# A change to a kernel

A Trainium2 kernel in Tile. Each change is traced through the code before it is run; then its result is given, and at the end why.

## The inputs

From the reference program:

~~~python
kernel_name = 'mk_adaln_attn_ffn_d1_seqx_r4_95f5b3'
~~~

The reference program's inputs, by name, type and shape:

~~~text
x: float32 [64, 64, 256]
condB_deltat: float32 [64]
itok_B_0_2: int32 [64]
L0_cond_amplitudes: float32 [64]
L0_cond_frequencies: float32 [64]
L0_attn_W_qkv: float32 [768, 256]
L0_attn_W_o: float32 [256, 256]
L0_attn_log_gamma: float32 [16]
L0_cond2_W1: float32 [256, 64]
L0_cond2_b1: float32 [64]
L0_cond2_v: float32 [64]
L0_ffn_clip_x: float32 [1]
L0_ffn_clip_down: float32 [1]
L0_ffn_w_gate: float32 [704, 256]
L0_ffn_w_up: float32 [704, 256]
L0_ffn_w_down: float32 [256, 704]
~~~

## The kernel

This version passes the check below. Parts that the changes do not touch are left out, as marked.

~~~python
import math
from contextlib import ExitStack
import concourse.bass as bass
import concourse.tile as tile
from concourse import mybir, bass_isa
from concourse.masks import make_identity
from concourse._compat import with_exitstack
F32 = mybir.dt.float32
BF16 = mybir.dt.bfloat16
I32 = mybir.dt.int32
I8 = mybir.dt.int8
I16 = mybir.dt.int16
AF = mybir.ActivationFunctionType
ALU = mybir.AluOpType
AX = mybir.AxisListType
P = 128
NEG = -1e30
QMAX = 127.0
LN_EPS = 1e-5
MAGIC = 12582912.0
@with_exitstack
def adaln_attn_ffn(
# ... lines 23 to 25 left out
    delta: bass.AP,
    itok: bass.AP,
    amp: bass.AP,
    freq: bass.AP,
    w_qkv: bass.AP,
    w_o: bass.AP,
    log_gamma: bass.AP,
    w1: bass.AP,
    b1: bass.AP,
# ... lines 35 to 41 left out
):
    nc = tc.nc
    B, S, D = x.shape
    NH = log_gamma.shape[0]
    E = D // NH
    A = w1.shape[1]
    FF = w_gate.shape[0]
    assert (S, D, E, A) == (64, 256, 16, 64)
    NT = B * S
    NN = NT // P
    GT = 4
    GW = GT * P
    GB = GW // S
    NG = NN // GT
    NPR = NH // 2
    NC = (FF + P - 1) // P
    LAST = FF - (NC - 1) * P
    xt = x.rearrange("b s d -> (b s) d").rearrange("(g t p) d -> g p t d", t=GT, p=P)
    ot = out.rearrange("b s d -> (b s) d").rearrange("(g t p) d -> g p t d", t=GT, p=P)
    const = ctx.enter_context(tc.tile_pool(name="const", bufs=1))
    big = ctx.enter_context(tc.tile_pool(name="big", bufs=1))
    xg = [
        const.tile([P, GT, D], F32, tag=f"x{g}", name=f"x{g}") for g in range(NG)
    ]
    def c32(name, *free):
        return const.tile([P, *free], F32, name=name)
    ident, identb = c32("ident", P), const.tile([P, P], BF16, name="identb")
    w1s, b1s, vb = c32("w1s", 2, A), c32("b1s", 1), c32("vb", P)
    clips, csig = c32("clips", 2), c32("csig", 2)
    hm = c32("hm", 2)
    pre, post, cloze = c32("pre", S), c32("post", S), c32("cloze", S)
    cs, sel, cnt = c32("cs", 2, NN), c32("sel", 3, NN), c32("cnt", NN)
    gam = c32("gam", 4, 2, 2 * S)
    wqT, wkT, wvT, woT = (c32(n, 2, D) for n in ("wqT", "wkT", "wvT", "woT"))
    wgT = const.tile([P, 2, FF], BF16, name="wgT")
    wuT = const.tile([P, 2, FF], BF16, name="wuT")
    wdT = const.tile([P, NC + 1, D], BF16, name="wdT")
    wscale = const.tile([P, 2, NC], F32, name="wscale")
    wdq = const.tile([P, 2, (NC + 1) * P], BF16, name="wdq")
    sd = const.tile([P, 2], F32, name="sd")
    dsc = const.tile([P, D], F32, name="dsc")
    def act_scale(cols, k, scale, inv, pt):
        mx = const.tile([P, 1], F32, name=f"mx{k}")
        nc.vector.tensor_reduce(mx, cols, AX.X, ALU.max)
        allmx = const.tile([P, 1], F32, name=f"allmx{k}")
        nc.tensor.transpose(pt, mx.to_broadcast([P, P]), ident)
        nc.vector.tensor_reduce(allmx, pt, AX.X, ALU.max)
        nc.vector.tensor_scalar(
            scale, allmx, csig[:, k : k + 1], 1.0 / QMAX, ALU.mult, ALU.mult
        )
        nc.vector.reciprocal(inv, scale)
    def busy(dst, n):
        for _ in range(n):
            nc.tensor.matmul(
                dst, wgT[:, 0, 0:P], wgT[:, 0, 0 : dst.shape[-1]], start=True, stop=True
            )
    with ExitStack() as actx:
        pool = actx.enter_context(tc.tile_pool(name="att", bufs=2))
        ps = actx.enter_context(
            tc.tile_pool(name="att_ps", bufs=4, space=bass.MemoryType.PSUM)
        )
        ps_sc = actx.enter_context(
            tc.tile_pool(name="att_sc", bufs=4, space=bass.MemoryType.PSUM)
# ... lines 105 to 115 left out
        pool_a = big.tile([P, 5, 2, GW], F32, tag="last", name="pooled_a")
        pool_b = big.tile([P, NG - 5, 2, GW], F32, name="pooled_b")
        pooled = [pool_a[:, g] if g < 5 else pool_b[:, g - 5] for g in range(NG)]
        xam = big.tile([P, 2 * NG + 2], F32, name="xam")
        spare = [False]
        def bank(name):
            if spare[0]:
                t = ps_sc.tile([P, 2, 2, 2 * S], F32, tag="sc", name=name)
                return t.rearrange("p i f c -> p (i f c)")
            return ps.tile([P, 512], F32, tag="bank", name=name)
        T = {}
        def scale_ys(g):
            if g == 0:
                ys = pool.tile([P, GT, D], F32, tag="ys", name="ys_0", bufs=1)
                for t in range(GT):
                    nc.scalar.activation(
                        ys[:, t], xg[0][:, t], AF.Copy, scale=cs[:, 1, t : t + 1]
                    )
                T["ys", g] = ys
                return
            tn = slice(g * GT, (g + 1) * GT)
            ys = pool.tile([P, GT, D], F32, tag="ys", name=f"ys_{g}", bufs=1)
            nc.gpsimd.tensor_tensor(
                ys, xg[g], cs[:, 1, tn].unsqueeze(2).to_broadcast([P, GT, D]), ALU.mult
            )
            T["ys", g] = ys
        def rotate(g, ts=range(GT)):
            xs, ys = xg[g], T["ys", g]
            if ts[0] == 0:
                xr = pool.tile([P, GT, D], F32, tag="xr", name=f"xr_{g}", bufs=1)
                T["xr", g] = xr
            else:
                xr = T["xr", g]
            if ts[-1] == GT - 1:
                del T["ys", g]
            for t in ts:
                c = cs[:, 0, g * GT + t : g * GT + t + 1]
                nc.vector.scalar_tensor_tensor(
                    xr[:, t, 0:P], xs[:, t, 0:P], c, ys[:, t, P:D], ALU.mult, ALU.subtract
                )
                nc.vector.scalar_tensor_tensor(
                    xr[:, t, P:D], xs[:, t, P:D], c, ys[:, t, 0:P], ALU.mult, ALU.add
                )
        def transposed_pair(g, u):
            dst = pool.tile([P, 2, GW], F32, tag="xT", name=f"x2T_{g}_{u}")
            pt = bank(f"px2T_{g}_{u}")
            for kc in range(2):
                for k in range(2):
                    nc.tensor.transpose(
                        pt[:, (2 * kc + k) * P : (2 * kc + k + 1) * P],
                        xg[g][:, 2 * u + k, kc * P : (kc + 1) * P],
# ... lines 167 to 173 left out
        def transposed(src, g, name):
            dst = pool.tile([P, 2, GW], F32, tag="xT", name=f"{name}_{g}")
            for kc in range(2):
                pt = bank(f"p{name}_{g}_{kc}")
                for t in range(GT):
                    nc.tensor.transpose(
                        pt[:, t * P : (t + 1) * P], src[:, t, kc * P : (kc + 1) * P], ident
                    )
                nc.scalar.copy(dst[:, kc, :], pt)
            return dst
        def by_token(g, r, w, name, between=None):
            xT = T["xT", g]
            pk = bank(f"{name}_{g}_{r}")
            for i in range(2):
                t = 2 * r + i
                for kc in range(2):
                    nc.tensor.matmul(
                        pk[:, i * D : (i + 1) * D],
                        xT[:, kc, t * P : (t + 1) * P],
                        w[:, kc, :],
                        start=(kc == 0),
                        stop=(kc == 1),
                    )
                if i == 0 and between:
                    between()
            return pk
        def keys(g, first=None, between=None):
            ssq = pool.tile([P, GT * NH], F32, tag="ssq", name=f"ssq_{g}")
            pks = []
            for r in range(2):
                pk = first if r == 0 and first else by_token(g, r, wkT, "pk")
                sq = pool.tile([P, 512], F32, tag="sq", name=f"sq_{g}_{r}")
                nc.scalar.activation(sq, pk, AF.Square)
                nc.vector.tensor_reduce(
                    ssq[:, r * 2 * NH : (r + 1) * 2 * NH],
                    sq.rearrange("p (h e) -> p h e", e=E),
                    AX.X,
                    ALU.add,
                )
                pks.append(pk)
                if r == 0 and between:
                    between()
            T["pk", g] = pks, ssq
        lneps = const.tile([P, 1], F32, name="lneps")
        def key_root(g):
            root = pool.tile([P, GT * NH], F32, tag="root", name=f"root_{g}")
            nc.scalar.activation(root, T["pk", g][1], AF.Sqrt, scale=1.0 / E, bias=lneps)
            T["root", g] = root
        def key_norm(g):
            pks, ssq = T.pop(("pk", g))
            var = pool.tile([P, GT * NH], F32, tag="var", name=f"var_{g}")
            nc.vector.tensor_scalar(var, ssq, 1.0 / E, LN_EPS, ALU.mult, ALU.add)
            root = T.pop(("root", g))
            r0 = pool.tile([P, GT * NH], F32, tag="r0", name=f"r0_{g}")
            nc.vector.reciprocal(r0, root)
            r1 = pool.tile([P, GT * NH], F32, tag="r1", name=f"r1_{g}")
            nc.vector.tensor_mul(r1, r0, r0)
            nc.vector.tensor_mul(r1, r1, var)
            nc.vector.tensor_scalar(r1, r1, -0.5, 1.5, ALU.mult, ALU.add)
            nc.vector.tensor_mul(r1, r1, r0)
            kn = pool.tile([P, GT, D], F32, tag="kn", name=f"kn_{g}", bufs=1)
            for r in range(2):
                nc.vector.tensor_tensor(
                    kn[:, 2 * r : 2 * r + 2, :].rearrange("p t (h e) -> p (t h) e", e=E),
                    pks[r].rearrange("p (h e) -> p h e", e=E),
                    r1[:, r * 2 * NH : (r + 1) * 2 * NH]
                    .unsqueeze(2)
                    .to_broadcast([P, 2 * NH, E]),
                    ALU.mult,
                )
            T["kn", g] = kn
        def keys_transposed(g):
            kn = T.pop(("kn", g))
            kT = pool.tile([P, 2, GW], F32, tag="kT", name=f"kT_{g}")
            for hf in range(2):
                pt = bank(f"pkT_{g}_{hf}")
                for t in range(GT):
                    nc.tensor.transpose(
                        pt[:, t * P : (t + 1) * P], kn[:, t, hf * P : (hf + 1) * P], ident
                    )
                nc.scalar.copy(kT[:, hf, :], pt)
            T["kT", g] = kT
        def queries(g):
            xT = T["xT", g]
            qbd = pool.tile([P, 2, GB, 2, S], F32, tag="qbd", name=f"qbd_{g}")
            for hf in range(2):
                pq = bank(f"pq_{g}_{hf}")
                for kc in range(2):
                    nc.tensor.matmul(
                        pq,
                        wqT[:, kc, hf * P : (hf + 1) * P],
# ... lines 265 to 268 left out
                for k in range(2):
                    nc.scalar.activation(
                        qbd[:, hf, :, k, :],
                        pq.rearrange("p (b s) -> p b s", s=S),
                        AF.Copy,
                        scale=hm[:, k : k + 1],
                    )
            T["qbd", g] = qbd
        def values(g):
            v = pool.tile([P, GT, D], F32, tag="v", name=f"v_{g}")
            for r in range(2):
                pv = by_token(g, r, wvT, "pv")
                nc.scalar.copy(
                    v[:, 2 * r : 2 * r + 2, :].rearrange("p t d -> p (t d)"), pv
                )
            T["v", g] = v
            del T["xT", g]
        def scores(g, r):
            qbd, kT = T["qbd", g], T["kT", g]
            banks = [
                ps_sc.tile([P, 2, 2, 2 * S], F32, tag="sc", name=f"psc_{g}_{r}_{p}")
                for p in range(4)
            ]
            for i in range(2):
                for hf in range(2):
                    for p in range(4):
                        rows = slice(32 * p, 32 * p + 32)
                        for k in range(2):
                            b = 4 * r + 2 * i + k
                            nc.tensor.matmul(
                                banks[p][k * S : (k + 1) * S, i, hf, :],
                                kT[rows, hf, b * S : (b + 1) * S],
                                qbd[rows, hf, b].rearrange("p k t -> p (k t)"),
                                start=True,
                                stop=True,
                            )
            T["psc", g, r] = banks
        def decay(g, r, on_pool=()):
            banks = T.pop(("psc", g, r))
            at = pool.tile([P, 4, 2, 2, 2, S], F32, tag="at", name=f"at_{g}_{r}")
            for p in range(4):
                dst = at[:, p].rearrange("p i f k t -> p i (f k t)")
                scores = banks[p].rearrange("p i f c -> p i (f c)")
                by = (
                    gam[:, p]
                    .rearrange("p f c -> p (f c)")
                    .unsqueeze(1)
                    .to_broadcast([P, 2, 4 * S])
                )
                if p in on_pool:
                    nc.scalar.copy(dst, scores)
                    nc.gpsimd.tensor_tensor(dst, dst, by, ALU.mult)
                else:
                    nc.vector.tensor_tensor(dst, scores, by, ALU.mult)
            T["at", g, r] = at
        def weighted(g, r):
# ... lines 325 to 329 left out
            for i in range(2):
                for hf in range(2):
                    for p in range(4):
                        for k in range(2):
                            half = slice(k * S, (k + 1) * S)
                            pair = hf * 4 + p
                            nc.tensor.matmul(
                                pys[k][32 * p : 32 * p + 32, i, hf, :],
                                v[half, 2 * r + i, pair * 2 * E : (pair + 1) * 2 * E],
# ... lines 339 to 343 left out
        def diagonal(g, r):
            pys = T.pop(("py", g, r))
            yT = pool.tile([P, 2, 2, 2, S], F32, tag="yT", name=f"yT_{g}_{r}")
            for k in range(2):
                y = yT.rearrange("p i f k t -> p (i f) k t")[:, :, k, :]
                q = pys[k].rearrange("p i f c -> p (i f) c")
                nc.scalar.activation(y, q[:, :, 0:S], AF.Copy, scale=hm[:, 0:1])
                nc.vector.scalar_tensor_tensor(
                    y, q[:, :, S : 2 * S], hm[:, 1:2], y, ALU.mult, ALU.add
                )
            T["yT", g, r] = yT
        def output(g, r):
            yT = T.pop(("yT", g, r))
            po = bank(f"po_{g}_{r}")
            for i in range(2):
                for hf in range(2):
                    nc.tensor.matmul(
                        po[:, i * D : (i + 1) * D],
                        yT[:, i, hf].rearrange("p k t -> p (k t)"),
# ... lines 363 to 367 left out
        def residual(g, r):
            xr = xg[g][:, 2 * r : 2 * r + 2, :].rearrange("p t d -> p (t d)")
            nc.vector.tensor_tensor(xr, T.pop(("po", g, r)), xr, ALU.add)
            if r and g < NG // 2:
                nc.sync.dma_start(out=ot[g], in_=xg[g])
        def mask_bias(g):
            tn = slice(g * GT, (g + 1) * GT)
            bias = pool.tile([P, GT, S], F32, tag="bias", name=f"bias_{g}")
            tmp = pool.tile([P, GT, S], F32, tag="biast", name=f"biast_{g}", bufs=1)
            for i, m in enumerate((pre, post, cloze)):
                dst = bias if i == 0 else tmp
                nc.gpsimd.tensor_tensor(
                    dst,
                    m.unsqueeze(1).to_broadcast([P, GT, S]),
                    sel[:, i, tn].unsqueeze(2).to_broadcast([P, GT, S]),
                    ALU.mult,
                )
                if i:
                    nc.gpsimd.tensor_tensor(bias, bias, tmp, ALU.add)
            T["bias", g] = bias
        both = (0, 1)
        def span(us):
            return slice(us[0], us[-1] + 1), slice(2 * us[0], 2 * us[-1] + 2)
        def hidden(g, us=both):
            pu, _ = span(us)
            pa = bank(f"pa_{g}_{us[0]}")[:, 0 : len(us) * P]
            x2v = T.pop(("x2T", g, us)).rearrange("p c (u k l) -> p c k u l", k=2, l=P)
            for kc in range(2):
                for k in range(2):
                    nc.tensor.matmul(
                        pa[k * A : (k + 1) * A, :],
                        w1s[:, kc, :],
# ... lines 400 to 403 left out
            th = pool.tile([P, 2 * P], F32, tag="th", name=f"th_{g}_{us[0]}")
# ... lines 405 to 407 left out
        def token_scores(g, us=both):
            psr = bank(f"psr_{g}_{us[0]}")[:, 0 : len(us) * P]
            nc.tensor.matmul(psr, vb, T.pop(("th", g, us)), start=True, stop=True)
            T["psr", g, us] = psr
        def token_scores_by_pair(g):
            psr = bank(f"psr_{g}")[:, 0 : 2 * P]
            for u in both:
                nc.tensor.matmul(
                    psr[:, u * P : (u + 1) * P],
                    vb,
                    T.pop(("th", g, (u,))),
                    start=True,
                    stop=True,
                )
            T["psr", g, both] = psr
        def softmax_shift(g, us=both, by=nc.vector):
# ... lines 424 to 426 left out
            if ms is None:
                ms = pool.tile([P, GT, S], F32, tag="ms", name=f"ms_{g}")
                T["ms", g] = ms
            ms = ms[:, pt]
            nc.vector.tensor_tensor(
                ms,
                T.pop(("psr", g, us)).rearrange("p (t l) -> p t l", l=S),
                T["bias", g][:, pt],
                ALU.add,
            )
            mx = pool.tile([P, GT], F32, tag="mx", name=f"mx_{g}_{us[0]}")[:, 0:n]
            nc.vector.tensor_reduce(mx, ms, AX.X, ALU.max)
            by.tensor_tensor(
                ms, ms, mx.unsqueeze(2).to_broadcast([P, n, S]), ALU.subtract
            )
        def softmax_power(g, us=both):
            ms = T["ms", g][:, span(us)[1]]
            nc.scalar.activation(ms, ms, AF.Exp)
        def softmax_exp(g, us=both):
            softmax_shift(g, us)
            softmax_power(g, us)
        def softmax_div(g, us=both, by=nc.vector):
# ... lines 449 to 451 left out
            ssum = pool.tile([P, GT], F32, tag="ssum", name=f"ssum_{g}_{us[0]}")[:, 0:n]
            nc.vector.tensor_reduce(ssum, ms, AX.X, ALU.add)
            rs = pool.tile([P, GT], F32, tag="rs", name=f"rs_{g}_{us[0]}")[:, 0:n]
            c = g * GT + 2 * us[0]
            nc.vector.tensor_mul(rs, ssum, cnt[:, c : c + n])
            nc.vector.reciprocal(rs, rs)
            by.tensor_tensor(
                ms, ms, rs.unsqueeze(2).to_broadcast([P, n, S]), ALU.mult
            )
        def weights_transposed(g, us=both, by_act=False):
# ... lines 462 to 464 left out
            for i, u in enumerate(us):
                nc.tensor.transpose(pp[:, i * P : (i + 1) * P], msv[:, u, :], ident)
            pT = pool.tile([P, GT, S], F32, tag="pT", name=f"pT_{g}_{us[0]}")
            pTv = pT[:, pt].rearrange("p t j -> p (t j)")
# ... lines 469 to 473 left out
        def pooling(g, us=both, kcs=(0, 1)):
# ... lines 475 to 482 left out
            for kc in kcs:
                for t in range(2 * us[0], 2 * us[-1] + 2):
                    for dh in range(2):
                        cols = slice(kc * P + dh * 64, kc * P + (dh + 1) * 64)
                        for k in range(2):
                            half = slice(k * S, (k + 1) * S)
                            nc.tensor.matmul(
                                pls[k][dh * 64 : (dh + 1) * 64, kc, t, :],
                                xs[half, t, cols],
# ... lines 492 to 495 left out
        def pooling_half(g, kc):
# ... lines 497 to 503 left out
            for t in range(GT):
                for dh in range(2):
                    cols = slice(kc * P + dh * 64, kc * P + (dh + 1) * 64)
                    for k in range(2):
                        half = slice(k * S, (k + 1) * S)
                        nc.tensor.matmul(
                            pls[k][dh * 64 : (dh + 1) * 64, t, :],
                            xs[half, t, cols],
# ... lines 512 to 516 left out
        def maxima_half(g, kc):
            for k in range(2):
                col = 2 * g + k if kc == 0 else 2 * NG + k
                nc.vector.tensor_reduce(
                    xam[:, col : col + 1],
                    T["plh", g, kc][k],
                    AX.XY,
                    ALU.max,
                    apply_absolute_value=True,
                )
        def copies_half(g, kc):
            pv = pooled[g].rearrange("p c (t k j) -> p c t k j", k=2, j=S)
            for k in range(2):
                nc.scalar.copy(pv[:, kc, :, k, :], T["plh", g, kc][k])
        def pooled_copies(g, us=both, ks=(0, 1)):
            pls, pt = T["pl", g, us], span(us)[1]
            pv = pooled[g].rearrange("p c (t k j) -> p c t k j", k=2, j=S)
            for k in ks:
                nc.scalar.copy(pv[:, :, pt, k, :], pls[k][:, :, pt])
        def pooled_maxima(g, us=both, from_copies=False):
            pls, pt = T["pl", g, us], span(us)[1]
            pv = pooled[g].rearrange("p c (t k j) -> p c t k j", k=2, j=S)
            for k in range(2):
                col = 2 * g + k if us[0] == 0 else 2 * NG + k
                nc.vector.tensor_reduce(
                    xam[:, col : col + 1],
                    pv[:, :, pt, k, :] if from_copies else pls[k][:, :, pt],
                    AX.XYZ,
                    ALU.max,
                    apply_absolute_value=True,
                )
        def pooling_out(g, us=both):
            pooled_copies(g, us)
            pooled_maxima(g, us, from_copies=True)
            del T["pl", g, us]
        with tc.tile_pool(name="prep", bufs=1) as prep:
            V = nc.vector
            def p32(name, *free):
                return prep.tile([P, *free], F32, name=name)
            lgb = p32("lgb", NH)
            row3 = prep.tile([1, 3, S], F32, name="row3")
            assert B == S
            tib = prep.tile([P, B], I32, name="tib")
            wq_nat, wo_nat = p32("wq_nat", 6, D), p32("wo_nat", 2, D)
            v1s = p32("v1s", 1)
            wqv = w_qkv.rearrange("(c p) d -> p c d", p=P)
            nc.scalar.dma_start(out=row3[:, 0], in_=delta.unsqueeze(0))
            nc.sync.dma_start(out=row3[:, 1], in_=freq.unsqueeze(0))
            nc.scalar.dma_start(out=row3[:, 2], in_=amp.unsqueeze(0))
            nc.sync.dma_start(out=xg[0][:, 0:2], in_=xt[0][:, 0:2])
            for c in (0, 2, 4):
                nc.sync.dma_start(out=wq_nat[:, c : c + 2, :], in_=wqv[:, c : c + 2, :])
                if c == 2:
                    nc.sync.dma_start(out=xg[0][:, 2:4], in_=xt[0][:, 2:4])
            nc.sync.dma_start(out=wo_nat, in_=w_o.rearrange("(c p) d -> p c d", p=P))
            nc.sync.dma_start(out=tib, in_=itok.partition_broadcast(P))
            nc.sync.dma_start(out=xg[1], in_=xt[1])
            nc.sync.dma_start(out=w1s, in_=w1.rearrange("(c p) a -> p c a", p=P))
            for k in range(2):
                rows = slice(k * A, (k + 1) * A)
                nc.sync.dma_start(out=b1s[rows], in_=b1.rearrange("(a o) -> a o", o=1))
                nc.sync.dma_start(out=v1s[rows], in_=v1.rearrange("(a o) -> a o", o=1))
            nc.sync.dma_start(out=clips[:, 0:1], in_=clip_x.partition_broadcast(P))
            nc.sync.dma_start(out=clips[:, 1:2], in_=clip_down.partition_broadcast(P))
            for g in range(2, NG):
                nc.sync.dma_start(out=xg[g], in_=xt[g])
            ones, col, sq32 = p32("ones", P), p32("col", P), p32("sq32", 32)
            row, tok = p32("row", 1), p32("tok", 1)
            V.memset(ones, 1.0)
            idle = bank("idle_0")
            def idle_0(n):
                for _ in range(n):
                    nc.tensor.matmul(idle[:, 0:P], ones, ones, start=True, stop=True)
            idle_0(3)
            rows_f, rows_a = bank("rows_f"), bank("rows_a")
            for i, rows in ((1, rows_f), (2, rows_a)):
                for k in range(2):
                    half = rows[k * S : (k + 1) * S]
                    dl = row3[:, 0].rearrange("o (n k) -> o k n", k=2)[:, k]
                    for dst, col_of, row_of in (
                        (half[:, 1 : 1 + NN], ones[0:1, 0:S], dl),
                        (half[:, 0:1], row3[:, i], ones[0:1, 0:1]),
                    ):
                        nc.tensor.matmul(dst, col_of, row_of, start=True, stop=True)
            idle_0(2)
            V.tensor_tensor_scan(col, ones, ones, -1.0, ALU.mult, ALU.add)
            V.transpose(sq32, col[:, 0:32])
            for k in range(P // 32):
                rows = slice(32 * k, 32 * (k + 1))
                V.tensor_scalar_add(row[rows], sq32[rows, 0:1], 32.0 * k)
            V.tensor_scalar(ident, col, row, None, ALU.is_equal)
            V.memset(lneps, LN_EPS)
            halfpi = p32("halfpi", 1)
            V.memset(halfpi, math.pi / 2.0)
            center, cb, rb = p32("center", P), p32("cb", P), p32("rb", 1)
            def block(dst, src):
                V.tensor_scalar(
                    dst, src, -(E - 1) / 2.0, 1.0 / E, ALU.add, ALU.mult
                )
                V.tensor_scalar(dst, dst, MAGIC, MAGIC, ALU.add, ALU.subtract)
            block(cb, col)
            nc.scalar.preload_act_table_set("natural_log_exp_and_others")
            nc.scalar.dma_start(out=lgb, in_=log_gamma.partition_broadcast(P))
            ang, turns, aabs = (p32(n, NN) for n in ("ang", "turns", "aabs"))
            lna, adt, sc = p32("lna", 1), p32("adt", NN), p32("sc", 2, NN)
            nc.scalar.activation(lna, rows_a[:, 0:1], AF.Ln)
            nc.scalar.activation(adt, rows_a[:, 1 : 1 + NN], AF.Exp, scale=lna)
            V.tensor_scalar_mul(ang, rows_f[:, 1 : 1 + NN], rows_f[:, 0:1])
            V.tensor_scalar(turns, ang, 1.0 / (2.0 * math.pi), MAGIC, ALU.mult, ALU.add)
            V.tensor_scalar_sub(turns, turns, MAGIC)
            c1 = 6.28125
            c2 = math.floor((2.0 * math.pi - c1) * 2.0**21) / 2.0**21
            c3 = 2.0 * math.pi - c1 - c2
            for part in (c1, c2, c3):
                V.scalar_tensor_tensor(ang, turns, -part, ang, ALU.mult, ALU.add)
            lim = 3.1415925
            V.tensor_scalar(ang, ang, lim, -lim, ALU.min, ALU.max)
            V.scalar_tensor_tensor(aabs, ang, -1.0, ang, ALU.mult, ALU.max)
            nc.scalar.activation(sc[:, 1, :], ang, AF.Sin)
            nc.scalar.activation(sc[:, 0, :], aabs, AF.Sin, bias=halfpi, scale=-1.0)
            block(rb, row)
            V.tensor_scalar(cb, cb, rb, 1.0 / E, ALU.is_equal, ALU.mult)
            V.tensor_sub(center, ident, cb)
            for k in (1, 0):
                V.tensor_mul(cs[:, k, :], sc[:, k, :], adt)
            def turn(dst, src, by, c):
                pt = bank(f"pw_{dst.name}")
                for kc in range(2):
                    for i in range(2):
                        nc.tensor.matmul(
                            pt[:, kc * D + i * P : kc * D + (i + 1) * P],
                            src[:, c + i, kc * P : (kc + 1) * P],
                            by,
                            start=True,
                            stop=True,
                        )
                return dst.rearrange("p c d -> p (c d)"), pt
            def turned(*args):
                spare[0] = True
                w, pt = turn(*args)
                spare[0] = False
                return w, pt
            def first_transposed(u):
                pt = bank(f"pxT_0_{u}")
                for kc in range(2):
                    for k in range(2):
                        nc.tensor.transpose(
                            pt[:, (2 * kc + k) * P : (2 * kc + k + 1) * P],
                            xr0[:, 2 * u + k, kc * P : (kc + 1) * P],
                            ident,
                        )
                nc.scalar.copy(
                    T["xT", 0][:, :, u * 2 * P : (u + 1) * 2 * P],
                    pt.rearrange("p (c l) -> p c l", c=2),
                )
            scale_ys(0)
            w, pt = turned(wqT, wq_nat, ident, 0)
            wk, ptk = turned(wkT, wq_nat, center, 2)
            rotate(0, range(2))
            gneg, gexp, gln, lgam = (
                p32(n, NH) for n in ("gneg", "gexp", "gln", "lgam")
            )
            V.scalar_tensor_tensor(gneg, lgb, -1.0, lgb, ALU.mult, ALU.min)
            for k in range(2):
                rows = slice(k * S, (k + 1) * S)
                V.tensor_scalar_add(tok[rows], row[rows], -float(k * S))
            V.tensor_copy(wk, ptk)
            rotate(0, range(2, GT))
            xr0 = T.pop(("xr", 0))
            T["xT", 0] = pool.tile([P, 2, GW], F32, tag="xT", name="xT_0")
            first_transposed(0)
            idle_0(1)
            nc.scalar.preload_act_table_set("natural_log_exp_and_others")
            nc.scalar.activation(gexp, gneg, AF.Exp)
            nc.scalar.activation(gln, gexp, AF.Ln, bias=1.0)
            pk0 = by_token(0, 0, wkT, "pk", lambda: first_transposed(1))
            V.tensor_copy(w, pt)
            V.tensor_scalar(hm[:, 0:1], sq32[:, 0:1], float(E), None, ALU.is_lt)
            V.tensor_scalar(hm[:, 1:2], hm[:, 0:1], -1.0, 1.0, ALU.mult, ALU.add)
            lag, npre = p32("lag", S), p32("npre", 2)
            V.tensor_scalar(lag, col[:, 0:S], tok, 0.0, ALU.subtract, ALU.max)
            V.scalar_tensor_tensor(lgam, lgb, 0.0, gln, ALU.min, ALU.subtract)
            for hf in range(2):
                V.tensor_tensor(
                    gam[:, :, hf, :].rearrange("p a (k t) -> p a k t", k=2),
                    lag.unsqueeze(1).unsqueeze(1).to_broadcast([P, 4, 2, S]),
                    lgam[:, hf * NPR : (hf + 1) * NPR]
                    .rearrange("p (a k) -> p a k", k=2)
                    .unsqueeze(3)
                    .to_broadcast([P, 4, 2, S]),
                    ALU.mult,
                )
            scale_ys(1)
            def powers_masks():
                nc.scalar.activation(gam, gam, AF.Exp)
                for k in range(2):
                    gk = gam[k * S : (k + 1) * S].rearrange("p a b (k t) -> p (a b k) t", k=2)
                    nc.gpsimd.affine_select(
                        out=gk, in_=gk, compare_op=ALU.is_ge, fill=0.0, base=0,
                        pattern=[[0, NH], [1, S]], channel_multiplier=-1,
                    )
                for m, op in ((pre, ALU.is_gt), (post, ALU.is_lt), (cloze, ALU.is_equal)):
                    V.tensor_scalar(m, col[:, 0:S], tok, NEG, op, ALU.mult)
                V.tensor_scalar_add(npre[:, 0:1], tok, 1.0)
                V.tensor_scalar(npre[:, 1:2], tok, -1.0, float(S), ALU.mult, ALU.add)
                V.tensor_copy(identb, ident)
                V.memset(vb, 0.0)
            keys(0, pk0, powers_masks)
            tf = p32("tf", NN)
            for k in range(2):
                rows = slice(k * S, (k + 1) * S)
                V.tensor_copy(
                    tf[rows].rearrange("p (u k) -> p u k", k=2),
                    tib[rows].rearrange("p (u c k) -> p u c k", c=2, k=2)[:, :, k, :],
                )
            V.tensor_single_scalar(sel[:, 0, :], tf, 0.0, ALU.is_equal)
            V.tensor_single_scalar(sel[:, 1, :], tf, 1.0, ALU.is_equal)
            V.tensor_add(sel[:, 2, :], sel[:, 0, :], sel[:, 1, :])
            w, pt = turned(wvT, wq_nat, ident, 4)
            nc.scalar.copy(w, pt)
            key_root(0)
            queries(0)
            w, pt = turned(woT, wo_nat, ident, 0)
            key_norm(0)
            for k in range(2):
                half = slice(k * A, (k + 1) * A)
                V.tensor_scalar_mul(vb[half, half], ones[half, half], v1s[half])
            V.tensor_copy(w, pt)
            V.tensor_scalar(sel[:, 2, :], sel[:, 2, :], -1.0, 1.0, ALU.mult, ALU.add)
            V.tensor_scalar_mul(cnt, sel[:, 2, :], float(S - 1))
            for k in range(2):
                V.scalar_tensor_tensor(
                    cnt, sel[:, k, :], npre[:, k : k + 1], cnt, ALU.mult, ALU.add
                )
            rotate(1)
            scale_ys(2)
            values(0)
            keys_transposed(0)
        wprep = actx.enter_context(tc.tile_pool(name="wprep", bufs=1))
        full = (NC - 1) * P
        wnat, wint = [], []
        for j, w in enumerate((w_gate, w_up)):
            nat = wprep.tile([P, NC, D], F32, name=f"wnat_{j}")
            nc.sync.dma_start(
                out=nat[:, 0 : NC - 1, :],
                in_=w[0:full, :].rearrange("(c p) d -> p c d", p=P),
            )
            for k in range(2):
                nc.sync.dma_start(
                    out=nat[k * LAST : (k + 1) * LAST, NC - 1, :], in_=w[full:, :]
                )
            wnat.append(nat)
        nat = wprep.tile([P, 2, FF], F32, name="wnat_d")
        nc.sync.dma_start(out=nat, in_=w_down.rearrange("(c p) i -> p c i", p=P))
        wnat.append(nat)
        wscales = [wscale[:, 0, :], wscale[:, 1, :], sd]
        winv = wprep.tile([P, 3, NC], F32, name="winv")
        w8 = [
            wprep.tile(list(nat.shape), I8, tag="w8", name=f"w8_{j}")
            for j, nat in enumerate(wnat)
        ]
        def weight_scale(j):
            n = NC if j < 2 else 2
            sc = wscales[j]
            nc.vector.tensor_reduce(
                sc, wnat[j], AX.X, ALU.max, apply_absolute_value=True
            )
            nc.vector.tensor_scalar_mul(sc, sc, 1.0 / QMAX)
            nc.vector.reciprocal(winv[:, j, :n], sc)
        def weight_round(j):
            for i in range(NC if j < 2 else 2):
                nc.scalar.activation(
                    w8[j][:, i, :], wnat[j][:, i, :], AF.Copy, scale=winv[:, j, i : i + 1]
                )
        def weight_widen(j):
            if j < 2:
                q = wprep.tile([P, NC, D], BF16, tag="wq", name=f"wq_{j}")
                nc.vector.tensor_copy(q, w8[j])
            else:
                q = wdq
                nc.vector.tensor_copy(q[:, :, 0:FF], w8[j])
                nc.vector.memset(q[:, :, FF : FF + P], 0.0)
                nc.vector.tensor_copy(q[:, :, FF + P :], q[:, :, full:FF])
            wint.append(q)
        def weight_transpose(j):
            q = wint[j]
            for c in range(NC):
                n = P if c < NC - 1 else LAST
                nc.sync.dma_start_transpose(
                    out=(wgT, wuT)[j][:, :, c * P : c * P + n], in_=q[:n, c, :]
                )
        for step in range(1, NG):
# ... lines 809 to 816 left out
            if p + 1 < NG:
                rotate(p + 1)
                if p + 2 < NG:
                    scale_ys(p + 2)
# ... lines 821 to 905 left out
        warm = const.tile([P, 1], F32, name="warm")
        nc.scalar.activation(warm, hm[:, 0:1], AF.Silu)
        pooled_maxima(q)
        pooling_half(a, 0)
# ... lines 910 to 922 left out
        sx = const.tile([P, 1], F32, name="sx")
        rx = const.tile([P, 1], F32, name="rx")
        act_scale(xam, 0, sx, rx, pmx0)
        busy(idle, 6)
    with ExitStack() as fctx:
        fp = fctx.enter_context(tc.tile_pool(name="ffn", bufs=1))
        assert 2 * LAST == P
        NP = NG // 2
        NF = 2 * (NC - 1)
        ps_f = ctx.enter_context(ExitStack())
        fw = ps_f.enter_context(tc.tile_pool(name="ffnw", bufs=2))
        ps_g = ps_f.enter_context(
            tc.tile_pool(name="ps_g", bufs=2, space=bass.MemoryType.PSUM)
        )
        xq = fp.tile([P, 2, NT], BF16, name="xq")
        hT = [
            (fp if j < NP - 1 else big).tile(
# ... lines 940 to 943 left out
        ham = fp.tile([P, NP * NC + 1], F32, name="ham")
# ... lines 945 to 955 left out
        wsx = fp.tile([P, 2, NC], F32, name="wsx")
        def to_int16(dst, src, inv, by_dve=False):
            if by_dve:
                nc.vector.tensor_scalar_mul(dst.bitcast(I16), src, inv)
            else:
                nc.scalar.activation(dst.bitcast(I16), src, AF.Copy, scale=inv)
        def clipped(dst):
            nc.vector.tensor_scalar(
                dst, dst.bitcast(I16), QMAX, -QMAX - 1.0, ALU.min, ALU.max
            )
        def integers(dst, src, inv, by_dve=False):
            to_int16(dst, src, inv, by_dve)
            clipped(dst)
        def first_tokens(g, kc):
            return xq[:, kc, g * GW : (g + 1) * GW], pooled[g][:, kc]
# ... lines 971 to 976 left out
        CHUNKS = (
# ... lines 978 to 985 left out
        STEPS = """
# ... lines 987 to 996 left out
        def step(what, i):
            if what == "t":
                x8s[i] = fw.tile([P, 2, GW], I8, tag="x8", name=f"x8_{i}")
# ... lines 1000 to 1005 left out
            wide = c < NC - 1
            ns = slice(ks[0], ks[-1] + 1) if wide else slice(0, 1)
            if what in "gu":
                w = wgT if what == "g" else wuT
                dst = ps_g.tile([P, 2, GW], F32, tag=f"p{what}", name=f"p{what}_{i}")
                for kc in range(2):
                    for k in ks:
                        g = 2 * j + k
                        nc.tensor.matmul(
                            dst[:, k, :] if wide else dst[k * LAST : (k + 1) * LAST, 0, :],
                            w[:, kc, c * P : min((c + 1) * P, FF)],
                            xq[:, kc, g * GW : (g + 1) * GW],
                            start=(kc == 0),
# ... lines 1019 to 1021 left out
            elif what == "s":
                gates[i] = fw.tile([P, 2, GW], F32, tag="gate", name=f"gate_{i}", bufs=3)
# ... lines 1024 to 1027 left out
            elif what == "c":
                ups[i] = fw.tile([P, 2, GW], F32, tag="up", name=f"up_{i}")
# ... lines 1030 to 1032 left out
            elif what == "p":
                hs[i] = hT[j][:, 2 * c + ns.start : 2 * c + ns.stop, :]
                if on_pool:
                    nc.gpsimd.tensor_tensor(hs[i], gates.pop(i), ups.pop(i), ALU.mult)
                else:
                    nc.vector.scalar_tensor_tensor(
                        hs[i], pgu.pop(("u", i)), wsx[:, 1, c : c + 1], gates.pop(i),
                        ALU.mult, ALU.mult,
                    )
            else:
                nc.vector.tensor_reduce(
                    ham[:, i : i + 1], hs.pop(i), AX.XY, ALU.max, apply_absolute_value=True
                )
        for s in STEPS.split():
            step(s[0], int(s[1:]))
        assert not (pgu or gates or ups or x8s or hs)
        for hc in range(2):
            pw = ps_g.tile([P, 2, 2 * GW], BF16, tag="pg", name=f"pwd_{hc}")
            for c in range(NC + 1):
                nc.tensor.transpose(
                    pw[:, 0, c * P : (c + 1) * P], wdq[:, hc, c * P : (c + 1) * P], identb
                )
# ... lines 1055 to 1058 left out
        pd = ps_g.tile([P, 2, GW], F32, tag="pu", name="pd")
        for hc in range(2):
            nc.tensor.transpose(
                pd[:, 0, hc * P : (hc + 1) * P],
                sd[:, hc : hc + 1].to_broadcast([P, P]),
# ... lines 1064 to 1066 left out
        idle = ps_g.tile([P, 2, GW], F32, tag="pg", name="idle")
        busy(idle[:, 0, :], 4)
        ps_f.close()
        fw = fctx.enter_context(tc.tile_pool(name="ffnd", bufs=2))
        ps_d = fctx.enter_context(
            tc.tile_pool(name="ps_d", bufs=4, space=bass.MemoryType.PSUM)
        )
        sh = fp.tile([P, 1], F32, name="sh")
        rh = fp.tile([P, 1], F32, name="rh")
        pmx = ps_d.tile([P, P], F32, tag="pmx", name="pmx_1", bufs=1)
        act_scale(ham[:, 0:nham], 1, sh, rh, pmx)
        busy(ps_d.tile([P, GW], F32, tag="idle", name="idle_f", bufs=1), 8)
        hq = {}
        def quantize(g):
            j, k = divmod(g, 2)
            if k == 0:
                hq[j] = fw.tile([P, NF + 1, GW], BF16, tag="hq", name=f"hq_{j}")
            rows = slice(k, NF + 1 - k, 2)
            at = 0
            for n in (1, 1, 2) if g == 0 else (2, 2) if g == NG - 1 else (4,):
                cols = slice(at * P, (at + n) * P)
                at += n
                dst, h = hq[j][:, rows, cols], hT[j][:, rows, cols]
                if g == NG - 1:
                    h8 = fw.tile([P, NC - 1, 2 * P], I8, tag="h8", name=f"h8_{at}", bufs=1)
# ... lines 1092 to 1100 left out
        def down(g):
# ... lines 1102 to 1105 left out
            for r in range(2):
                tiles = slice(2 * r, 2 * r + 2)
                for n in (1, 1) if g == NG - 1 and r else (2,):
                    pdn = ps_d.tile([P, n, D], F32, tag="pdn", name=f"pdn_{g}_{at}")
                    for i in range(n):
                        tok = slice((at + i) * P, (at + i + 1) * P)
                        for c in range(NC):
                            last = c == NC - 1
                            nc.tensor.matmul(
                                pdn[:, i, :],
                                hq[j][:, NF if last else 2 * c + k, tok],
                                wdT[:, c + k if last else c, :],
                                start=(c == 0),
                                stop=(c == NC - 1),
                            )
                    some = slice(at, at + n)
                    at += n
                    y, by = (
                        (res[:, some], nc.gpsimd) if g < NG - 1 else (pdn, nc.vector)
                    )
                    nc.vector.tensor_tensor(
                        y, pdn, dsc.unsqueeze(1).to_broadcast([P, n, D]), ALU.mult
                    )
                    if plain:
                        xr = xg[g][:, some, :]
                        by.tensor_tensor(xr, y, xr, ALU.add)
                        nc.sync.dma_start(out=ot[g][:, some, :], in_=xr)
            if not plain:
                nc.gpsimd.dma_start(out=ot[g], in_=res, accum_op=ALU.add)
        for g in range(NG + 1):
            if g < NG:
# ... lines 1137 to 1142 left out
_INS = [
# ... lines 1144 to 1160 left out
def kernel(**inputs):
# ... lines 1162 to 1166 left out
    for name in _INS:
        a = _np.ascontiguousarray(inputs[name])
        arrays[f"in_{name}_dram"] = a
        args.append(
            nc.dram_tensor(
# ... lines 1172 to 1175 left out
    args.append(nc.dram_tensor("out_0_dram", shape, F32, kind="ExternalOutput").ap())
# ... lines 1177 to 1181 left out
~~~

## The check

Each version is built for the chip and then run in the instruction-level simulator with its race detector on. The run must end, and the outputs must be finite and agree with the reference within bounds. A version can fail by a data race, a semaphore race, a deadlock, NaN or inf, wrong values, a read of memory that it has not written, or a refusal by the build. The simulator fills memory that was never written with NaN and refuses most reads of bytes that still belong to an earlier tile. Tile gives a tile its slot at its first write; tiles of one tag take their slots in the order in which the code first writes them, while other ready work may be reordered; a deadlock over slots is found when the kernel is built.

## Change 1, to the kernel above

~~~diff
--- before.py
+++ after.py
@@ -553,10 +553,11 @@
             V = nc.vector
             def p32(name, *free):
                 return prep.tile([P, *free], F32, name=name)
-            lgb = p32("lgb", NH)
+            lmin, lgr = p32("lmin", NH), prep.tile([1, NH], F32, name="lgr")
             row3 = prep.tile([1, 3, S], F32, name="row3")
             assert B == S
-            tib = prep.tile([P, B], I32, name="tib")
+            tir = prep.tile([1, B], I32, name="tir")
+            tfr = prep.tile([1, B], F32, name="tfr")
             wq_nat, wo_nat = p32("wq_nat", 6, D), p32("wo_nat", 2, D)
             v1s = p32("v1s", 1)
             wqv = w_qkv.rearrange("(c p) d -> p c d", p=P)
@@ -569,7 +570,6 @@
                 if c == 2:
                     nc.sync.dma_start(out=xg[0][:, 2:4], in_=xt[0][:, 2:4])
             nc.sync.dma_start(out=wo_nat, in_=w_o.rearrange("(c p) d -> p c d", p=P))
-            nc.sync.dma_start(out=tib, in_=itok.partition_broadcast(P))
             nc.sync.dma_start(out=xg[1], in_=xt[1])
             nc.sync.dma_start(out=w1s, in_=w1.rearrange("(c p) a -> p c a", p=P))
             for k in range(2):
@@ -599,6 +599,8 @@
                     ):
                         nc.tensor.matmul(dst, col_of, row_of, start=True, stop=True)
             idle_0(2)
+            rows_g = rows_f[:, S : S + NH]
+            nc.tensor.matmul(rows_g, ones[0:1, :], lgr, start=True, stop=True)
             V.tensor_tensor_scan(col, ones, ones, -1.0, ALU.mult, ALU.add)
             V.transpose(sq32, col[:, 0:32])
             for k in range(P // 32):
@@ -616,7 +618,8 @@
                 V.tensor_scalar(dst, dst, MAGIC, MAGIC, ALU.add, ALU.subtract)
             block(cb, col)
             nc.scalar.preload_act_table_set("natural_log_exp_and_others")
-            nc.scalar.dma_start(out=lgb, in_=log_gamma.partition_broadcast(P))
+            nc.scalar.dma_start(out=lgr, in_=log_gamma.unsqueeze(0))
+            nc.scalar.dma_start(out=tir, in_=itok.unsqueeze(0))
             ang, turns, aabs = (p32(n, NN) for n in ("ang", "turns", "aabs"))
             lna, adt, sc = p32("lna", 1), p32("adt", NN), p32("sc", 2, NN)
             nc.scalar.activation(lna, rows_a[:, 0:1], AF.Ln)
@@ -676,26 +679,35 @@
             gneg, gexp, gln, lgam = (
                 p32(n, NH) for n in ("gneg", "gexp", "gln", "lgam")
             )
-            V.scalar_tensor_tensor(gneg, lgb, -1.0, lgb, ALU.mult, ALU.min)
+            V.tensor_copy(tfr, tir)
+            V.tensor_scalar(lmin, rows_g, 0.0, None, ALU.min)
+            V.scalar_tensor_tensor(gneg, lmin, 2.0, rows_g, ALU.mult, ALU.subtract)
+            V.tensor_copy(wk, ptk)
+            rotate(0, range(2, GT))
             for k in range(2):
                 rows = slice(k * S, (k + 1) * S)
                 V.tensor_scalar_add(tok[rows], row[rows], -float(k * S))
-            V.tensor_copy(wk, ptk)
-            rotate(0, range(2, GT))
+            lag, npre = p32("lag", S), p32("npre", 2)
+            V.tensor_scalar(lag, col[:, 0:S], tok, 0.0, ALU.subtract, ALU.max)
             xr0 = T.pop(("xr", 0))
             T["xT", 0] = pool.tile([P, 2, GW], F32, tag="xT", name="xT_0")
             first_transposed(0)
+            rows_t = rows_a[:, S : S + B]
+            nc.tensor.matmul(rows_t, ones[0:1, :], tfr, start=True, stop=True)
             idle_0(1)
             nc.scalar.preload_act_table_set("natural_log_exp_and_others")
             nc.scalar.activation(gexp, gneg, AF.Exp)
             nc.scalar.activation(gln, gexp, AF.Ln, bias=1.0)
             pk0 = by_token(0, 0, wkT, "pk", lambda: first_transposed(1))
             V.tensor_copy(w, pt)
-            V.tensor_scalar(hm[:, 0:1], sq32[:, 0:1], float(E), None, ALU.is_lt)
-            V.tensor_scalar(hm[:, 1:2], hm[:, 0:1], -1.0, 1.0, ALU.mult, ALU.add)
-            lag, npre = p32("lag", S), p32("npre", 2)
-            V.tensor_scalar(lag, col[:, 0:S], tok, 0.0, ALU.subtract, ALU.max)
-            V.scalar_tensor_tensor(lgam, lgb, 0.0, gln, ALU.min, ALU.subtract)
+            tf = p32("tf", NN)
+            for k in range(2):
+                rows = slice(k * S, (k + 1) * S)
+                V.tensor_copy(
+                    tf[rows].rearrange("p (u k) -> p u k", k=2),
+                    rows_t[rows].rearrange("p (u c k) -> p u c k", c=2, k=2)[:, :, k, :],
+                )
+            V.tensor_sub(lgam, lmin, gln)
             for hf in range(2):
                 V.tensor_tensor(
                     gam[:, :, hf, :].rearrange("p a (k t) -> p a k t", k=2),
@@ -707,6 +719,8 @@
                     ALU.mult,
                 )
             scale_ys(1)
+            V.tensor_scalar(hm[:, 0:1], sq32[:, 0:1], float(E), None, ALU.is_lt)
+            V.tensor_scalar(hm[:, 1:2], hm[:, 0:1], -1.0, 1.0, ALU.mult, ALU.add)
             def powers_masks():
                 nc.scalar.activation(gam, gam, AF.Exp)
                 for k in range(2):
@@ -722,13 +736,6 @@
                 V.tensor_copy(identb, ident)
                 V.memset(vb, 0.0)
             keys(0, pk0, powers_masks)
-            tf = p32("tf", NN)
-            for k in range(2):
-                rows = slice(k * S, (k + 1) * S)
-                V.tensor_copy(
-                    tf[rows].rearrange("p (u k) -> p u k", k=2),
-                    tib[rows].rearrange("p (u c k) -> p u c k", c=2, k=2)[:, :, k, :],
-                )
             V.tensor_single_scalar(sel[:, 0, :], tf, 0.0, ALU.is_equal)
             V.tensor_single_scalar(sel[:, 1, :], tf, 1.0, ALU.is_equal)
             V.tensor_add(sel[:, 2, :], sel[:, 0, :], sel[:, 1, :])
~~~

### Trace

1. Hunks, in order.
 - Declarations: `lgb` [P, NH] gives way to `lmin` [P, NH] and `lgr` [1, NH]. `tib` [P, B] I32 gives way to `tir` [1, B] I32 and `tfr` [1, B] F32. All sit in pool `prep`, bufs=1, each under its own tag.
 - The broadcast load of `itok` into `tib` on the sync queue is removed.
 - After `idle_0(2)`: `rows_g = rows_f[:, S : S + NH]` and a matmul into it from `ones[0:1, :]` and `lgr`.
 - After `preload_act_table_set`: the broadcast load of `lgb` becomes a one-row load of `lgr`, and a one-row load of `tir` is added on the scalar queue.
 - `tfr`, `lmin` and `gneg` are computed on Vector. The `wk` copy and the second `rotate` move above the `tok` loop, and `lag` and `npre` move up.
 - After `first_transposed(0)`: a matmul of `tfr` into `rows_t = rows_a[:, S : S + B]`.
 - `tf` is now copied from `rows_t`, before `keys`, and `lgam` becomes `lmin - gln`.
 - `hm` moves below `scale_ys(1)`, and the old `tf` block is removed.

2. Shapes. S = 64, and `assert B == S` gives B = 64. NT = 4096, so NN = 32, NG = 8 and GW = 512. E = 16 with D = 256 gives NH = 16. `rows_f` is a [128, 512] fp32 bank. Its earlier columns in use are 0 and 1 to 32, and `rows_g` is columns 64 to 79. `rows_t` is columns 64 to 127 of `rows_a`. Everything is in bounds and no columns are shared.

3. Does the `start=True` of the new matmul damage the earlier columns of `rows_f`? The Trainium skill's PSUM page says that such a matmul clears written-bits over the bank and not data, and nothing accumulates onto columns 0 to 32 afterwards. Their values stay. The same holds for `rows_a`.

4. Who writes `lgr` before the matmul reads it? The reader is `nc.tensor.matmul(rows_g, ones[0:1, :], lgr, start=True, stop=True)`, placed straight after `idle_0(2)` and before `V.tensor_tensor_scan(col, ones, ones, ...)`.
 The only writer is `nc.scalar.dma_start(out=lgr, in_=log_gamma.unsqueeze(0))`. It stands after the scan, the `ident` build, `block(cb, col)` and the table preload. In the code's order the read comes first.

5. Could another line fill `lgr` earlier under that name? The early scalar loads are `row3[:, 0]` and `row3[:, 2]`, and the sync loads fill `row3[:, 1]`, `xg`, `wq_nat`, `wo_nat`, `w1s`, `b1s`, `v1s` and `clips`. None names `lgr`, and no memset touches it. `lgr` has a tag of its own, so no other tile supplies its bytes by design.
 Is any code between the matmul and the load deferred, so that the matmul would be traced later? The matmul is a plain statement in the `prep` block, not inside a function such as `powers_masks`. It is traced at its place.

6. Could the scheduler turn the pair round? Dependencies are taken from the access history in traced order. The matmul finds no earlier writer of `lgr`, so no wait on the load attaches to it. The load, coming later, is a write after a read: it must wait for the matmul. The order is therefore fixed the wrong way round, on every schedule. In addition, a tile gets its slot at its first write, so at the read `lgr` has no written bytes of its own. The matmul reads 16 fp32 values in partition 0 that nothing wrote.

7. The consequence, if the read were let through: unwritten memory is NaN, `rows_g` would be NaN in all 128 partitions, and `gneg` and then `gam` would follow. The unwritten read comes before any of that.

8. The same question for the other new row: `tir` is loaded just after `lgr`, `V.tensor_copy(tfr, tir)` comes later at the `gneg` lines, and the matmul into `rows_t` follows the copy in code order. Writer precedes reader at each link, so `tfr` is sound. The copy from I32 to F32 is a Vector conversion, and the old code made the same conversion from `tib`.

9. Bank slots. Tag `bank` has 4 slots: `idle_0`, `rows_f`, `rows_a`, then `pxT_0_0`. The `turned` calls take from `ps_sc` instead. The fifth tile, `pk_0_0`, needs a free slot: that of `idle_0`, whose last use `idle_0(1)` stands before it, will do. The sixth, `pxT_0_1`, needs one more: that of `rows_f`, whose last reader is `gneg`, traced before it, will do. The seventh is `pk` for r = 1 in `keys`. It could take the slot of `rows_a`, now read last by the two `tf` copies, which are traced before `keys(0, pk0, powers_masks)`. Those copies wait only on the `rows_t` matmul, already ahead on TensorE. No cycle is formed.

10. Operand rules. `V.scalar_tensor_tensor(gneg, lmin, 2.0, rows_g, ...)` has one tensor in PSUM and one in SBUF, within the one-PSUM-input rule of the PSUM page. `tensor_scalar(lmin, rows_g, ...)` reads one PSUM tensor. The `tf` copies read PSUM at 4-byte elements. The matmul operands `ones[0:1, :]` and the one-row tiles both start at partition 0, with 128 output partitions and at most 64 columns.

11. Arithmetic. `gneg` was min(-l, l). The new form is 2·min(l, 0) - l, which is l for negative l and -l otherwise: the same. `lgam` was min(l, 0) - `gln`, and `lmin - gln` equals it. `tf` keeps the indexing (u, c, k) = (16, 2, 2) and the row halves, so its values match.

12. Moved writes. `tok` is written before `lag` reads it. `npre` is written in `powers_masks`, after its declaration. `hm` is written before its later readers, `queries(0)` and `diagonal` among them. The old broadcast writers of `lgb` and `tib` have no remaining readers. The left-out lines of `queries` and the rest do not bear on `lgr`.

13. Weighing. The slot order, operands, values and `tfr` path close. One fault is certain: the matmul into `rows_g` is traced before the only load of `lgr`, and no order can mend it. The forecast is a refusal over a read of never-written memory. NaN downstream would be a second consequence of that read, and a builder complaint over the tile without a slot would be another form of it.

Verdict before the run: it reads memory that it has not written, or goes out of bounds (chance of passing: 3 in 100).

### Result

The version read memory that it had not written, or went out of bounds.

~~~text
RuntimeError: Attempt to read data for sbuf tensor lgr_114 (id: 45) accessed memory that's uninitialized
~~~

## Trying a fix

Step 4 found this fault, and step 6 fixed its order. The message's `lgr_114` is the tile `lgr`, read by the `rows_g` matmul before its only load. That matmul has to be traced after the load, which can keep its place behind the table preload.

~~~diff
--- before.py
+++ after.py
@@ -600,6 +600,4 @@
                         nc.tensor.matmul(dst, col_of, row_of, start=True, stop=True)
             idle_0(2)
-            rows_g = rows_f[:, S : S + NH]
-            nc.tensor.matmul(rows_g, ones[0:1, :], lgr, start=True, stop=True)
             V.tensor_tensor_scan(col, ones, ones, -1.0, ALU.mult, ALU.add)
             V.transpose(sq32, col[:, 0:32])
@@ -621,4 +619,6 @@
             nc.scalar.dma_start(out=lgr, in_=log_gamma.unsqueeze(0))
             nc.scalar.dma_start(out=tir, in_=itok.unsqueeze(0))
+            rows_g = rows_f[:, S : S + NH]
+            nc.tensor.matmul(rows_g, ones[0:1, :], lgr, start=True, stop=True)
             ang, turns, aabs = (p32(n, NN) for n in ("ang", "turns", "aabs"))
             lna, adt, sc = p32("lna", 1), p32("adt", NN), p32("sc", 2, NN)
~~~

The matmul now finds the load of `lgr` as an earlier writer and waits for it. It still precedes `lmin` and `gneg`, and touches only columns 64 to 79 of `rows_f`, so the angle columns keep their data. No tile or bank is added and the slot order stays. The remaining risk is a second fault hidden behind the first, in the `tfr` or `rows_t` path or the moved vector lines; those were recounted and close. Chance of passing: 91 in 100.

The patched version passed the check.

The pass confirms that the moved matmul waits for the load of `lgr` and that nothing hidden behind it fails the check; the patched version was not run on a chip. The patch cures the fault. Both loads keep their place, and the matmul keeps its turn between `idle_0(2)` and the first `turned` call. The code shows another place to mend: the load could stand beside the early `row3` loads instead.

## Why change 1 failed

Tile takes dependencies from the accesses in traced order, so a read traced ahead of its only writer has nothing to wait for, and the load becomes a write after that read. Before the change, the only readers of `lgb` were the `gneg` and `lgam` lines, both traced after its load.

The order comes from the code, the refusal from the message. A chip would be harmed too: the matmul would take whatever bytes SBUF held (not run).

The trace in hindsight. The forecast was right. Step 4 decided it by setting the reader's place against the only writer's, and step 6 showed that no schedule turns the pair round.

The result settles the doubt of step 13 between a refused read, NaN downstream and a builder complaint. The bank order of step 9 holds: the patched version adds no tile, keeps that order, and builds and passes.

To carry over. When a change adds or moves a read of a tile, on any engine, check that a load or another write of the bytes it reads stands before it in the code, since Tile orders a write that is traced later behind the read.
